# A change to a kernel

A Trainium2 kernel in raw Bass. Each change is traced through the code before it is run; then its result is given, and at the end why.

## The inputs

The reference program's inputs, by name, type and shape:

~~~text
x: float32 [16, 64, 512]
ctx_4096: float32 [16, 64, 512]
mask_1x1xSxS2_ff0: float32 [1, 1, 64, 64]
L0_xattn_Wq: float32 [512, 4096]
L0_xattn_Wk: float32 [512, 512]
L0_xattn_Wv: float32 [512, 512]
L0_xattn_Wo: float32 [4096, 512]
L0_ffn_base_W: float32 [512, 512]
L0_ffn_gate_W: float32 [28, 512]
L0_ffn_lora_A: float32 [28, 8, 512]
L0_ffn_lora_B: float32 [28, 512, 8]
L1_xattn_Wq: float32 [4096, 512]
L1_xattn_Wk: float32 [1024, 512]
L1_xattn_Wv: float32 [1024, 512]
L1_xattn_Wo: float32 [512, 4096]
L1_xattn_q_norm_w: float32 [128]
L1_xattn_k_norm_w: float32 [128]
L1_ffn_W_base: float32 [512, 512]
L1_ffn_gate_W: float32 [8, 512]
L1_ffn_A: float32 [8, 8, 512]
L1_ffn_B: float32 [8, 512, 8]
L2_ffn_router_w: float32 [4, 512]
L2_ffn_A: float32 [4, 16, 512]
L2_ffn_B: float32 [4, 512, 16]
L3_xattn_Wq_w: float32 [512, 512]
L3_xattn_Wq_b: float32 [512]
L3_xattn_Wk_w: float32 [512, 512]
L3_xattn_Wk_b: float32 [512]
L3_xattn_fn_w: float32 [512]
L3_xattn_qn_w: float32 [512]
L3_xattn_kn_w: float32 [512]
L3_ffn_weight: float32 [512, 512]
L3_ffn_bias: float32 [512]
L3_ffn_centroids: float32 [64, 512]
L3_ffn_assignments: int32 [512]
~~~

## The kernel

This version passes the check below. Parts that the changes do not touch are left out, as marked.

~~~python
import concourse.bass as bass
from concourse import mybir
P = 128
B, S, D = 16, 64, 512
TOK = B * S
NT = TOK // P
KT = D // P
HD = 128
HQ = 4
NHG = 32 // HQ
STEPS = NHG * NT
TEMPERATURE, THRESHOLD = 0.1, 0.01
LN_SLOT = STEPS - 4
LN_EPS = 1e-5
# ... lines 15 to 44 left out
def need(eng, sem, value):
    if isinstance(value, int) and value <= 0:
        return
    eng.wait_ge(sem, value)
class Sems:
    def __init__(self, nc, layer):
        self._nc, self._layer, self._of = nc, layer, {}
    def __getitem__(self, what):
        if what not in self._of:
            self._of[what] = self._nc.alloc_semaphore(f"{self._layer}_{what}")
        return self._of[what]
def build(nc, io):
    f32, f32r, i32, u32 = mybir.dt.float32, mybir.dt.float32r, mybir.dt.int32, mybir.dt.uint32
    ALU, ACT, AX = mybir.AluOpType, mybir.ActivationFunctionType, mybir.AxisListType
    sb = lambda name, shape, dt=f32: nc.alloc_sbuf_tensor(name, [P, *shape], dt)
    ps = lambda name, shape: nc.alloc_psum_tensor(name, [P, *shape], f32)
# ... lines 61 to 69 left out
    half = lambda n: arena[:, n * 4096:(n + 1) * 4096].rearrange("p (n h c) -> p n h c", n=NT, h=2)
# ... lines 71 to 74 left out
    q_sb = sb("q_sb", [D])
    k_sb = sb("k_sb", [2 * HD])
    qT = sb("qT", [2, 2, HQ, S], f32r)
# ... lines 78 to 80 left out
    s_sb = sb("s_sb", [2 * P])
    prob = sb("prob", [D])
    pT = sb("pT", [2, D], f32r)
    oT = sb("oT", [2, HQ, P], f32r)
    xn = sb("xn", [2, D])
# ... lines 86 to 88 left out
    mv = sb("mv", [NT, 2])
    nmr = sb("nmr", [NT])
    rstd = sb("rstd", [NT])
    var_eps = sb("var_eps", [NT])
# ... lines 93 to 96 left out
    ssq = sb("ssq", [2, 5])
    ms_eps = sb("ms_eps", [2, 5])
    rms = sb("rms", [2, 5])
    mask = sb("mask", [S])
# ... lines 101 to 108 stand in the diff
    logits = sb("logits", [32])
    top = sb("top", [8])
    top_at = sb("top_at", [8], u32)
    pick = sb("pick", [2, 32])
    gate = sb("gate", [32])
    small = sb("small", [16])
    q_any = sb("q_any", [NT])
    psQ, psKV, psY = (ps(n, [D]) for n in ("psQ", "psKV", "psY"))
    psTP = ps("psTP", [2, D])
    psT, psP = psTP[:, 0], psTP[:, 1]
    psSO = ps("psSO", [3, D])
    psS, psO, psS0, psO0 = psSO[:, 0], psSO[:, 1:3], psSO[:, 0:2], psSO[:, 2]
    setup = Sems(nc, "setup")
    ld = Sems(nc, "ld")
    A = Sems(nc, "attn")
    ln_even, ln_odd = Sems(nc, "ln_even"), Sems(nc, "ln_odd")
    LNS = [ln_even, ln_odd, ln_even, ln_odd, Sems(nc, "ln_l2"), ln_odd, ln_even, ln_odd]
    out_done = nc.alloc_semaphore("out_done")
    FS = Sems(nc, "ffn")
    M, N3, C3 = Sems(nc, "m2"), Sems(nc, "a3"), Sems(nc, "c3")
    chain = nc.alloc_semaphore("dve_chain")
    var_eps_ready = nc.alloc_semaphore("var_eps_ready")
    def ln_at(ln, n):
        return sum(other is LNS[ln] for other in LNS[:ln]) * NT + n
# ... lines 133 to 144 left out
    FF = [Ffn(0, 1, 28, 8, True, 2.0, 10, 34), Ffn(1, 3, 8, 8, True, 2.0, 28, 67), Ffn(2, 5, 4, 16, False, 4.0, 31, 67)]
    WQ_DENSE = [8, 17]
    class Attn:
# ... lines 148 to 165 left out
        scale = HD ** -0.5
# ... lines 167 to 193 left out
    def slices(bank):
        return bank[:].rearrange("p (k t) -> p k t", k=KT)
# ... lines 196 to 218 left out
    def xn_slot(ln, n):
        return {5: 1, 6: 0, 7: 0}.get(ln, n % 2)
# ... lines 221 to 225 left out
        if ln in (3, 7):
# ... lines 227 to 234 left out
    def ring3(n):
        return (psKV, psS, psY)[n % 3]
# ... lines 237 to 266 left out
    def rows_of(b):
        return slice(b * S, (b + 1) * S)
# ... lines 269 to 273 left out
    def hit(n):
        return hits[:, n * 64:(n + 1) * 64]
    def kept(n):
        return stage_o[:, n] if n < 4 else stage_kv[:, n - 4] if n < 6 else stage_q[:, n - 6]
    bias_row = {"q": 0, "o": 64}
# ... lines 279 to 305 left out
    def _(sp):
# ... lines 307 to 325 left out
        for c, what in enumerate(("qn1", "kn1")):
            sp.dma_start(wqk[:, c:c + 1], io[what]).then_inc(ld["small"], 16)
        sp.dma_start(fnc[:], io["fnc"]).then_inc(ld["small"], 16)
        for half in range(2):
# ... lines 330 to 356 left out
        for what, r in (("bq3", bias_row["q"]), ("bias3", bias_row["o"])):
            for at in (r, r + 32):
                sp.dma_start(wide[at:at + 1], io[what]).then_inc(ld["vec_in"], 16)
# ... lines 360 to 374 left out
        for j, what in enumerate(("kn3", "qn3")):
            sp.dma_start(stage_o[:, j], row_of(what)).then_inc(ld["fn_in"], 16)
# ... lines 377 to 381 left out
        sp.wait_ge(LNS[5]["tr"], ln_at(5, NT))
        sp.dma_start(xn[:, 1], row_of("fn_w")).then_inc(ld["fn_in"], 16)
# ... lines 384 to 389 left out
        sp.dma_start(q_sb[0:64].bitcast(i32), io["asg"].to_broadcast([64, D])).then_inc(ld["asg_in"], 16)
# ... lines 391 to 395 left out
    def _(pool):
        g = nc.gpsimd
        g.memset(minus_half[:], -0.5).then_inc(setup["const"], 1)
        g.memset(ident[:], 0.0).then_inc(setup["const"], 1)
        pool.wait_ge(setup["const"], 2)
        g.affine_select(out=ident[:], in_=ident[:], compare_op=ALU.not_equal, fill=1.0, base=0,
                        pattern=[[-1, P]], channel_multiplier=1).then_inc(setup["const"], 1)
        def low(what, dst, stage, hi_count, done=None):
            pool.wait_ge(ld[what + "_hi"], hi_count)
            g.tensor_tensor(dst[LO], stage, dst[HI].bitcast(f32), ALU.subtract).then_inc(ld[done or what + "_lo"], 1)
        def low_ctx(half):
            for k in range(2):
                low("ctx", (ctx_part(HI, k, half), ctx_part(LO, k, half)),
                    stage_o[:, k].rearrange("p (n b t) -> p n b t", n=4, b=2), half * 4 + k + 1)
        def halves(t, *at):
            return t[(slice(None), HI, *at)], t[(slice(None), LO, *at)]
# ... lines 412 to 418 stand in the diff
                            ALU.pow).then_inc(LNS[ln]["rstd"], 1)
        def ln_norm(ln, n):
            s = LNS[ln]
            pool.wait_ge(s["rstd"], ln_at(ln, n + 1))
            need(pool, s["tr"], ln_at(ln, n))
            g.tensor_scalar(xn[:, xn_slot(ln, n)], x[:, n], mv[:, n, 0:1], rstd[:, n:n + 1], ALU.subtract,
                            ALU.mult).then_inc(s["xn"], 1)
        g.memset(ones[:], 1.0).then_inc(setup["const"], 1)
        g.iota(iota[:], [[1, 32]], base=0, channel_multiplier=0,
               allow_small_or_imprecise_dtypes=True).then_inc(setup["const"], 1)
        g.iota(row_id[:], [[0, 1]], base=0, channel_multiplier=1,
               allow_small_or_imprecise_dtypes=True).then_inc(setup["const"], 1)
        g.memset(block8[:], 1.0).then_inc(setup["const"], 1)
        groups = block8[:].rearrange("p (g e) -> p g e", e=8)
        pool.wait_ge(setup["const"], 7)
        g.affine_select(out=groups, in_=groups, compare_op=ALU.is_ge, fill=0.0, base=0,
                        pattern=[[-8, 16], [0, 8]], channel_multiplier=1).then_inc(setup["const"], 1)
        pool.wait_ge(setup["const"], 8)
        g.affine_select(out=groups, in_=groups, compare_op=ALU.is_ge, fill=0.0, base=7,
                        pattern=[[8, 16], [0, 8]], channel_multiplier=-1).then_inc(setup["const"], 1)
# ... lines 439 to 482 left out
        def power(what, n, col):
            pool.wait_ge(N3["ms_" + what], n + 1)
            g.tensor_tensor(small[:, col + 1:col + 2], small[:, col:col + 1], minus_half[:, 0:1],
                            ALU.pow).then_inc(N3["pw_" + what], 1)
# ... lines 487 to 493 left out
        for t in steps(pool, STEPS, L1.unroll, L1.lead, L1.done):
# ... lines 495 to 507 left out
            if t.t == STEPS - 2:
                low_b(FF[1], 66)
# ... lines 510 to 522 left out
        def scale_wk(k):
            if k == 1:
                pool.wait_ge(ld["wo_in"], 19 * 16)
                pool.wait_ge(ld["small"], 80)
            g.tensor_scalar(stage_o[:, k], stage_o[:, k], fnc[:, k:k + 1], None, ALU.mult).then_inc(N3["wk_scaled"], 1)
        def low_wk(k):
            low("wo", halves(wo, k), stage_o[:, k], 67 + (k or KT))
# ... lines 530 to 536 stand in the diff
            if 0 <= n - 1 < NT:
                power("k", n - 1, 4)
            if 0 <= t - 1 < NT:
                pool.wait_ge(M["kvs_hi"], t)
# ... lines 541 to 545 left out
            if 0 <= e - 2 < NT:
                ln_rstd(6, e - 2)
                ln_nmr(6, e - 2, LNS[5]["xn"])
            if 0 <= t - 1 < NT:
                pool.wait_ge(M["q_hi"], t)
                if e >= 0:
                    pool.wait_ge(FS["hid"], 2 * NT + e + 1)
                g.tensor_tensor(q_e[:, LO], q_sb[:], q_e[:, HI].bitcast(f32), ALU.subtract).then_inc(M["q_lo"], 1)
# ... lines 554 to 559 left out
        for n in range(NT):
            ln_rstd(4, n)
            pool.wait_ge(LNS[4]["rstd"], ln_at(4, n + 1))
            g.tensor_scalar(nmr[:, n:n + 1], mv[:, n, 0:1], rstd[:, n:n + 1], -1.0, ALU.mult,
                            ALU.mult).then_inc(M["nmr"], 1)
# ... lines 565 to 582 left out
        for p in range(NT + 2):
# ... lines 584 to 597 left out
            if 0 <= b < NT:
                ln_rstd(7, b)
                pool.wait_ge(LNS[7]["rstd"], ln_at(7, b + 1))
                pool.wait_ge(LNS[6]["xn"], ln_at(6, NT))
# ... lines 602 to 604 left out
    def _(pe):
        mm, tr = nc.tensor.matmul, nc.tensor.transpose
# ... lines 607 to 642 left out
        def attention(a, next_ln):
            s, keys = A, a.keys
            def scores(u):
# ... lines 646 to 655 left out
                for b in range(2):
                    for hp in range(2):
# ... lines 658 to 662 left out
                        bank, at = (psS0[:, b], hp * 2 * keys) if a.index == 0 else (psS, (hp * 2 + b) * 2 * keys)
# ... lines 664 to 694 left out
            def kv_proj(st):
# ... lines 696 to 704 left out
                if st.static and a.index == 0 and st.t < NT:
                    half = st.t // 4
# ... lines 707 to 863 left out
        def experts(f, n):
# ... lines 865 to 870 left out
            for j in range(f.parts):
                passes = ((HI, HI), (HI, LO)) if f.stacked else PASSES
                for i, (hl, wl) in enumerate(passes):
                    if f.dense:
                        out, rows = by_eight(ring3(n)[:]), b_rows(f, wl, j)
                    else:
                        out, rows = halves_of(psKV[:]), b2_rows(wl)
# ... lines 878 to 934 left out
        def value_product(u):
# ... lines 936 to 938 left out
            if u == 0:
                pe.wait_ge(FS["hidT_lo"], 2 * NT)
# ... lines 941 to 946 left out
        def norm6_transpose(n):
            def free():
# ... lines 949 to 956 left out
                if n == 6:
                    pe.wait_ge(FS["hidT_lo"], 3 * NT)
            ln_transpose(6, n, free)
        def middle_step(t):
# ... lines 961 to 965 left out
            if 0 <= t - 4 < NT:
                def free():
                    if t == 4:
                        pe.wait_ge(FS["hid"], 2 * NT)
# ... lines 970 to 992 left out
            if 0 <= t - 2 < NT:
                u = t - 2
                pe.wait_ge(s["y"], u + 1)
                need(pe, s["x_add"], u)
                if u == 0:
                    pe.wait_ge(FS["x_add"], 2 * NT - 2)
                for c in range(KT):
                    i = tr(psY[:, c * P:(c + 1) * P], y_T[:, c * P:(c + 1) * P], ident[:])
                i.then_inc(s["y_tr"], 1)
# ... lines 1002 to 1009 stand in the diff
                pe.wait_ge(s["qT_lo"], n + 1)
                pe.wait_ge(s["kT_lo"], min(n + 2, NT))
                need(pe, s["exp"], n)
                for k in range(KT):
                    for i, (ql, kl) in enumerate(PASSES):
                        m = mm(psO[:, 0, 0:2 * P].rearrange("p (n b c) -> p n b c", n=2, b=2), qT3[:, ql, k, :],
                               kT3_pair(kl, n, k), start=k == 0 and i == 0, stop=k == KT - 1 and i == 2)
                m.then_inc(s["scores"], 1)
            def q_transpose(n):
                pe.wait_ge(s["q_sb"], n + 1)
# ... lines 1020 to 1023 left out
                for k in range(KT):
                    i = tr(psT[:, k * P:(k + 1) * P], q_sb[:, k * P:(k + 1) * P], ident[:])
# ... lines 1026 to 1040 left out
            def p_transpose(n):
# ... lines 1042 to 1045 left out
                tr(psO[:, 1, 0:P], s_sb[:, 0:P], ident[:]).then_inc(s["p_tr"], 1)
# ... lines 1047 to 1053 left out
            def similarity(n):
                pe.wait_ge(LNS[next_ln]["lo"], ln_at(next_ln, n + 1))
                if n == 0:
                    pe.wait_ge(ld["wkv_lo"], 33)
                    pe.wait_ge(FS["hid"], 3 * NT)
# ... lines 1059 to 1064 left out
            def dense(n, first=0, last=KT):
# ... lines 1066 to 1078 left out
                if last == KT:
                    add_bias(dense_bank(n)[:], "o").then_inc(C3["dense"], 1)
# ... lines 1081 to 1086 left out
            for p in range(NT):
# ... lines 1088 to 1111 left out
                if p < 4:
                    if p == 0:
                        pe.wait_ge(FS["x_add"], 3 * NT)
# ... lines 1115 to 1119 left out
                if 0 <= d:
                    dense(d)
# ... lines 1122 to 1126 left out
            dense(NT - 4, 0, 3)
            p_transpose(NT - 2)
            dense(NT - 4, 3, KT)
# ... lines 1130 to 1132 left out
            dense(NT - 3, 0, 2)
            norm_transpose(NT - 2)
            dense(NT - 3, 2, 3)
            p_transpose(NT - 1)
            dense(NT - 3, 3, KT)
            attend(NT - 1)
            similarity(NT - 2)
            dense(NT - 2, 0, 3)
            norm_transpose(NT - 1)
            dense(NT - 2, 3, KT)
            similarity(NT - 1)
            dense(NT - 1, 0, 2)
# ... lines 1145 to 1151 stand in the diff
            mm(psT[:], s_sb[0:64, 0:P], prob[0:64, :], start=True, stop=True).then_inc(C3["rows"], 1)
            dense(NT - 1, 3, KT)
        def idle_products(count):
            for _ in range(count):
                mm(psKV[:, 0:P], ident[:], ident[:], start=True, stop=True)
        pe.wait_ge(setup["const"], 3)
# ... lines 1158 to 1163 left out
        for t in range(NT + 3):
            ffn_step(FF[0], 2, t)
        attention(L1, 3)
        for t in range(NT + 3):
            ffn_step(FF[1], 4, t)
            if t == NT - 1:
                hidden_transpose(FF[1], NT - 1)
# ... lines 1171 to 1173 left out
            elif t >= NT:
# ... lines 1175 to 1179 left out
    def _(act):
        copy = lambda o, i: nc.scalar.activation(o, i, ACT.Copy)
        def ln_hi(ln, n):
            s = LNS[ln]
            act.wait_ge(s["tr"], ln_at(ln, n + 1))
            copy(lat_all(HI, n), slices(ln_bank(ln, n))).then_inc(s["hi"], 1)
        def high(what, dst, stage, in_count):
            act.wait_ge(ld[what + "_in"], in_count)
            copy(dst, stage).then_inc(ld[what + "_hi"], 1)
        def first_wq(k):
            act.wait_ge(ld[f"slot{k}"], 16)
            copy(wq[:, HI, k], stage_q[:, k]).then_inc(ld["wq_hi"], 1)
# ... lines 1192 to 1209 left out
        def hidden_hi(f, n):
# ... lines 1211 to 1213 left out
            copy(hidT(f, n)[0:f.rows, HI, 0:f.parts],
                 hid_bank(f, n)[0:f.rows].rearrange("p (j t) -> p j t", t=P)).then_inc(s["hidT_hi"], 1)
# ... lines 1216 to 1218 left out
        def attention(a, next_ln):
            s, keys = A, a.keys
            def squares(st):
                n = st.res(2)
                act.wait_ge(s["wq_used"], st.t * 4 + 4)
                for h in range(HQ):
                    i = nc.scalar.activation(junk_q[h], q_bank(st)[:, h * HD:(h + 1) * HD], ACT.Square,
                                             accum_out=ssq[:, n, h:h + 1])
# ... lines 1227 to 1237 left out
            def exps(u):
# ... lines 1239 to 1241 left out
                for j in range(4):
                    at = slice(j * keys, (j + 1) * keys)
                    if a.rms:
                        e = nc.scalar.activation(prob[:, at], s_sb[:, at], ACT.Exp,
                                                 bias=neg_mx[:, j:j + 1], scale=1.0, accum_out=sums[:, j:j + 1])
                    else:
                        e = nc.scalar.activation(prob[:, at], wide[:, at], ACT.Exp,
                                                 bias=neg_mx[:, j:j + 1], scale=a.scale,
                                                 accum_out=sums[:, j:j + 1])
# ... lines 1251 to 1259 left out
            def kT_hi(st):
                act.wait_ge(s["k_tr"], a.kv_n(st) + 1)
                if a.rms:
                    nc.scalar.activation(a.kT[:, st.res(a.ring), HI], psKV[:, 0:HD], ACT.Identity,
                                         scale=wqk[:, 2:3]).then_inc(s["kT_hi"], 1)
                    return
                copy(a.kT[:, st.res(a.ring), HI], psKV[:, 0:2 * keys]).then_inc(s["kT_hi"], 1)
            def kv_read(st):
                act.wait_ge(s["kv"], a.kv_n(st) + 1)
                need(act, s["k_tr"], a.kv_n(st))
                if a.rms:
                    need(act, s["ms"], rms_at(st.t - 2))
                    nc.scalar.activation(junk_k, psKV[:, 0:HD], ACT.Square,
                                         accum_out=ssq[:, st.res(2), 4:5]).then_inc(s["squares"], 1)
# ... lines 1274 to 1422 left out
        def after0(t):
            if t < 8:
                hl, k = t // 4, t % 4
                copy(ctxT[:, hl, k].rearrange("p (n b t) -> p n b t", n=NT, b=2),
                     hT[:, hl, k, :, 0:4:3, :].bitcast(f32)).then_inc(setup["ctxT"], 1)
            if 4 <= t < 8:
                act.wait_ge(setup["ctxT"], t + 1)
                high_wq1(9, t - 4)
            if t == 7:
                act.wait_ge(FS["gate_a"], NT)
                high_wkv(5)
        def ctx_exp(n):
            act.wait_ge(ld[f"slot{n % 4}"], (n // 4 + 2) * 16)
            nc.scalar.activation(xn[:, 0], stage_q[:, n % 4], ACT.Square,
                                 accum_out=sq_rf[:, n:n + 1]).then_inc(N3["f_sq"], 1)
            act.wait_ge(M["k_max"], n + 1)
            nc.scalar.activation(stage_q[:, n % 4], stage_q[:, n % 4], ACT.Exp, bias=neg_mx[:, n % 4:n % 4 + 1],
                                 scale=1.0, accum_out=sums[:, n % 4:n % 4 + 1]).then_inc(M["e"], 1)
        def wk_hi(k):
            act.wait_ge(N3["wk_scaled"], k or KT)
            copy(wo[:, HI, k], stage_o[:, k]).then_inc(ld["wo_hi"], 1)
        def after1(t):
            if t == 3:
                act.wait_ge(ld["vec_in"], 64)
                act.wait_ge(ld["vec_zero"], 1)
                for r in bias_row.values():
# ... lines 1449 to 1455 stand in the diff
                act.wait_ge(LNS[3]["tr"], ln_at(3, NT))
            if 4 <= t < 6:
                ctx_exp(t - 4)
            if t == NT + 2:
                act.wait_ge(FS["experts"], 2 * NT)
                wk_hi(0)
            if t == 8:
                act.wait_ge(FS["gate_a"], 2 * NT)
                high_wkv(15, 136)
                high("wkv", b2_rows(HI), stage_kv[:, :, 2 * P:4 * P], 16 * 16)
        def ln_norm_act(ln, n):
            act.wait_ge(M[f"nmr{ln}"], n + 1)
# ... lines 1468 to 1473 stand in the diff
        def eT_hi(n):
            act.wait_ge(M["e_tr"], n + 1)
            need(act, M["kv"], n)
            copy(eT[:, HI], slices(psE)).then_inc(M["eT_hi"], 1)
        def kvs_hi(n):
            act.wait_ge(M["kvs"], n + 1)
            need(act, M["out"], n - 1)
            copy(kvs_r[:, n % 2, HI, 0:P], kvs).then_inc(M["kvs_hi"], 1)
        def k_squares(n):
# ... lines 1483 to 1485 left out
            nc.scalar.activation(junk_3, k_in, ACT.Square, accum_out=small[:, 7:8]).then_inc(N3["k_sq"], 1)
        def middle_step(t):
            s, f, e, n = M, FF[2], t - 5, t - 9
# ... lines 1489 to 1492 left out
            if t < NT:
                eT_hi(t)
            if t == 1:
# ... lines 1496 to 1501 stand in the diff
                nc.scalar.activation(q_sb[:], x[:, t - 1], ACT.Exp, bias=nmr[:, t - 1:t],
                                     scale=rstd[:, t - 1:t]).then_inc(s["q_exp"], 1)
            if 0 <= t - 4 < NT:
# ... lines 1505 to 1509 left out
            if 0 <= t - 1 < NT:
                act.wait_ge(s["q_exp"], t)
                need(act, s["out"], t - 1)
                copy(q_e[:, HI], q_sb[:]).then_inc(s["q_hi"], 1)
# ... lines 1514 to 1517 left out
            if t in (10, 11):
                act.wait_ge(ld["wo_in"], 20 * 16)
                for k in range(2 * (t - 10), 2 * (t - 10) + 2):
                    copy(wq[:, HI, k], stage_o[:, k]).then_inc(ld["wq_hi"], 1)
# ... lines 1522 to 1527 left out
        def cross_attention(next_ln):
            s = N3
            def f_hi(n):
                act.wait_ge(s["f"], n + 1)
                need(act, s["attend"], n - 1)
                copy(f_rs[n % 2][:, HI], stage_q[:, n % 3]).then_inc(s["f_hi"], 1)
            def qT_hi(n):
                act.wait_ge(s["q_tr"], n + 1)
                need(act, s["scores"], n)
                copy(qT3[:, HI], slices(psT)).then_inc(s["qT_hi"], 1)
            def exps(n):
                act.wait_ge(s["neg_max"], n + 1)
                need(act, s["p_tr"], n)
                for b in range(2):
                    rows = slice(b * S, (b + 1) * S)
                    i = nc.scalar.activation(s_sb[rows, b * S:(b + 1) * S], own_scores(n, b), ACT.Exp,
                                             bias=small[rows, 10:11], scale=small[rows, 9:10],
                                             accum_out=small[rows, 11:12])
                i.then_inc(s["exp"], 1)
            def pT_hi(n):
                act.wait_ge(s["p_tr"], n + 1)
                need(act, s["attend"], n)
                copy(pT3[:, HI], psO[:, 1, 0:P]).then_inc(s["pT_hi"], 1)
            def q_read(n):
                act.wait_ge(s["q"], n + 1)
                need(act, s["q_tr"], n)
                copy(q_sb[:], psQ[:]).then_inc(s["q_sb"], 1)
                need(act, s["ms_q"], n)
                act.wait_ge(s["k_sq"], min(n + 4, NT))
                nc.scalar.activation(junk_3, psQ[:], ACT.Square, accum_out=small[:, 8:9]).then_inc(s["q_sq"], 1)
            def hit_exps(n):
                act.wait_ge(C3["neg_max"], n + 1)
                need(act, C3["hits"], n)
                nc.scalar.activation(hit_exp[:], psS[:, 0:64], ACT.Exp, bias=small[:, 13:14],
                                     scale=1.0 / TEMPERATURE, accum_out=small[:, 14:15]).then_inc(C3["exp"], 1)
            for p in range(NT + 3):
# ... lines 1564 to 1569 stand in the diff
                    k_squares(p + 3)
                if 0 <= a < NT:
                    qT_hi(a)
                if 0 <= b < NT:
# ... lines 1574 to 1585 left out
                if p == 0:
                    act.wait_ge(FS["gate_a"], 3 * NT)
# ... lines 1588 to 1591 left out
                if p in (3, 4):
                    ln_hi(next_ln, c)
                    f_hi(a)
                if p < 3:
# ... lines 1596 to 1601 stand in the diff
                    if p == 0:
                        act.wait_ge(s["k"], 4)
                    high("wo", w3(HI, p), stage_o[:, p], 21 * 16)
                if 0 <= c < NT:
                    hit_exps(c)
        act.wait_ge(A["wo_used"], STEPS * 4)
        for t in range(NT + 3):
            ffn_step(FF[0], 2, t)
# ... lines 1610 to 1612 left out
        for t in range(NT + 3):
            ffn_step(FF[1], 4, t)
# ... lines 1615 to 1621 left out
    def _(dve):
        V = nc.vector
# ... lines 1624 to 1630 left out
        def link(instruction):
            dve.wait_ge(chain, mark(instruction))
# ... lines 1633 to 1636 left out
        def ln_stats(ln, n):
            s = LNS[ln]
            link(V.bn_stats(bn[:, n % 2], x[:, n]))
            V.bn_aggr(mv[:, n], bn[:, n % 2]).then_inc(s["var"], 1)
# ... lines 1641 to 1643 left out
        def low_ctx(half):
            for k in range(2, KT):
                dve.wait_ge(ld["ctx_hi"], half * 4 + k + 1)
                sub_hi(ctx_part(LO, k, half), stage_o[:, k].rearrange("p (n b t) -> p n b t", n=4, b=2),
                       ctx_part(HI, k, half)).then_inc(ld["ctx_lo_v"], 1)
        def ln_norm(ln, n):
            s = LNS[ln]
            dve.wait_ge(s["rstd"], ln_at(ln, n + 1))
            need(dve, s["tr"], ln_at(ln, n if ln in (4, 5) else n - 1))
            V.tensor_scalar(xn[:, xn_slot(ln, n)], x[:, n], mv[:, n, 0:1], rstd[:, n:n + 1], ALU.subtract,
                            ALU.mult).then_inc(s["xn"], 1)
        def ln_lo(ln, n):
            s = LNS[ln]
            dve.wait_ge(s["hi"], ln_at(ln, n + 1))
            sub_hi(lat_all(LO, n), slices(ln_bank(ln, n)), lat_all(HI, n)).then_inc(s["lo"], 1)
        def hidden_lo(f, n):
            dve.wait_ge(FS["hidT_hi"], f.done + n + 1)
            if f.stacked:
                sub_hi(hidT(f, n)[f.rows:f.b_rows, HI, 0], hid_bank(f, n)[0:f.rows],
                       hidT(f, n)[0:f.rows, HI, 0]).then_inc(FS["hidT_lo"], 1)
                return
            sub_hi(hidT(f, n)[0:f.rows, LO, 0:f.parts], hid_bank(f, n)[0:f.rows].rearrange("p (j t) -> p j t", t=P),
                   hidT(f, n)[0:f.rows, HI, 0:f.parts]).then_inc(FS["hidT_lo"], 1)
        def gates(f, t, u=None, next_ln=None, head=False, found=None):
            s, done, E, R = FS, f.done, f.E, f.R
            def hid():
                need(dve, s["hid_tr"], done + t)
                by_expert = lambda ap: ap.rearrange("p (e r) -> p e r", e=E)
                V.scalar_tensor_tensor(by_expert(hid_src(f, t)), by_expert(gate_bank(f, t)[:, E:f.width]), small[:, 3:4],
                                       gate[:, 0:E].unsqueeze(2).to_broadcast([P, E, R]), ALU.mult,
                                       ALU.mult).then_inc(s["hid"], 1)
            def gates_of_logits():
                dve.wait_ge(chain, mark(V.tensor_scalar(small[:, 2:3], small[:, 1:2], 1.0, 1.0 / f.scale, ALU.add, ALU.mult)))
                shares = mark(V.reciprocal(small[:, 3:4], small[:, 2:3]))
                link(V.scalar_tensor_tensor(pick[:, 1, 0:E], iota[:, 0:E], top_at[:, 1:2],
                                            small[:, 1:2].to_broadcast([P, E]), ALU.is_equal, ALU.mult))
                dve.wait_ge(chain, shares)
                link(V.scalar_tensor_tensor(gate[:, 0:E], iota[:, 0:E], top_at[:, 0:1], pick[:, 1, 0:E], ALU.is_equal, ALU.add))
            adds = u is not None
            if found:
                dve.wait_ge(s["exp"], done + t + 1)
                dve.wait_ge(chain, found)
                gates_of_logits()
                hid()
                return
            if f.index == 0 and t == 0:
                dve.wait_ge(setup["const"], 6)
            dve.wait_ge(s["gate_a"], done + t + 1)
            values = gate_bank(f, t)[:, 0:E]
            if E < 8:
                link(V.tensor_copy(logits[:, 0:E], values))
                values = logits[:, 0:8]
            V.max(top[:], values).then_inc(s["top"], 1)
            if adds:
                dve.wait_ge(s["x_add"], done + u + 1)
                stats = mark(V.bn_stats(bn[:, u % 2], x[:, u]))
            dve.wait_ge(s["top"], done + t + 1)
            found = mark(V.max_index(top_at[:], top[:], values))
            if adds:
                dve.wait_ge(chain, stats)
                V.bn_aggr(mv[:, u], bn[:, u % 2]).then_inc(LNS[next_ln]["var"], 1)
            if head:
                return found
            dve.wait_ge(s["exp"], done + t + 1)
            dve.wait_ge(chain, found)
            gates_of_logits()
            hid()
        def attention(a, next_ln):
# ... lines 1712 to 1787 left out
            def x_add(w):
                n = w.res(NT)
                dve.wait_ge(s["wo_used"], w.c * 4 + 4)
                V.tensor_tensor(x[:, n], x[:, n], psY[:], ALU.add).then_inc(s["x_add"], 1)
# ... lines 1792 to 1812 left out
            for t in steps(dve, STEPS, a.unroll, a.lead, a.done):
# ... lines 1814 to 1898 left out
                if a.index == 0 and t.static and t.t < NT:
                    if t.t == 0:
                        low_ctx(1)
                        dve.wait_ge(ld["small"], 80)
                        link(V.tensor_tensor(wqk[:, 2:3], wqk[:, 0:1], wqk[:, 1:2], ALU.mult))
# ... lines 1904 to 1908 left out
            x_add(before)
            oT_lo(last)
            last_stats(before)
            hidden_lo(FF[a.index], 0)
            ln_lo(next_ln, 5)
            ln_norm(next_ln, 6)
            gates(FF[a.index], 1)
            x_add(last)
            hidden_lo(FF[a.index], 1)
            last_stats(last)
        col = lambda c: small[:, c:c + 1]
        def mean_square(what, n, src, dst):
            dve.wait_ge(N3[what + "_sq"], n + 1)
            V.tensor_scalar(col(dst), col(src), 1.0 / D, RMS_EPS3, ALU.mult, ALU.add).then_inc(N3["ms_" + what], 1)
        def features(n):
            if n == 0:
                dve.wait_ge(ld["fn_in"], 48)
# ... lines 1926 to 1935 stand in the diff
        def ffn_step(f, next_ln, t):
            u, norms = t - 2, norms_of(f, t)
            adds = 0 <= u < NT
# ... lines 1939 to 1949 left out
            if t == 2:
                gates(f, t)
# ... lines 1952 to 1954 left out
                stats_after(f, next_ln, u)
            elif 2 < t < NT:
                gates(f, t, u, next_ln)
            elif adds:
                stats_after(f, next_ln, u)
            if norms and t >= NT:
                ln_lo(next_ln, t - 3)
            if t == 3:
                ln_lo(f.ln, NT - 1)
            if f.index == 0 and t == 3:
# ... lines 1965 to 1972 stand in the diff
                    link(V.tensor_copy(kvs_r[:, j, HI, P:P + GRP], block8[:, 0:P:8]))
# ... lines 1974 to 1981 stand in the diff
                            negate=True).then_inc(M["k_max"], 1)
        def k_read(n):
            if n == 0:
# ... lines 1985 to 1988 left out
            V.scalar_tensor_tensor(halves_of(k_in), halves_of(k_bank(n)), rf[:, n:n + 1],
                                   stage_kv[:, :, 2 * P:4 * P], ALU.mult, ALU.add).then_inc(N3["k_in"], 1)
# ... lines 1991 to 2000 left out
        def value_norm(u):
            heads_of = lambda ap: ap.rearrange("p c (h e) -> p c h e", e=8)
            dve.wait_ge(M["out"], u + 1)
            link(V.reciprocal(r_sum.rearrange("p (c h) -> p c h", c=KT), out_T[:, :, P:P + GRP]))
            need(dve, M["y_tr"], u)
            V.tensor_tensor(heads_of(y_T.rearrange("p (c t) -> p c t", c=KT)), heads_of(out_T[:, :, 0:P]),
                            r_sum.rearrange("p (c h) -> p c h", c=KT).unsqueeze(3).to_broadcast([P, KT, GRP, 8]),
                            ALU.mult).then_inc(M["y"], 1)
        def eT_lo(n):
            dve.wait_ge(M["eT_hi"], n + 1)
            sub_hi(eT[:, LO], slices(psE), eT[:, HI]).then_inc(M["eT_lo"], 1)
        def middle_step(t):
            s, f, e, n = M, FF[2], t - 5, t - 9
            if t < 5:
                eT_lo(t)
            if t == 1:
# ... lines 2017 to 2023 stand in the diff
                dve.wait_ge(s["kv"], t)
                link(V.reciprocal(small[:, 12:13], sums[:, (t - 1) % 4:(t - 1) % 4 + 1]))
                need(dve, s["kvs_lo"], t - 1)
                own = 0 if t < NT else P
                V.scalar_tensor_tensor(kvs, psK2[:, own:own + P], small[:, 12:13], block8[:], ALU.mult,
# ... lines 2029 to 2043 stand in the diff
                experts_add(f, e - 1)
            if 0 <= t - 4 < NT:
                ln_lo(5, t - 4)
            if t == 7:
                dve.wait_ge(N3["f_sq"], NT)
                V.tensor_scalar(ms_rf, sq_rf, 1.0 / D, RMS_EPS3, ALU.mult, ALU.add).then_inc(N3["ms_f"], 1)
# ... lines 2050 to 2063 left out
            if t == 6:
                dve.wait_ge(ld["vec_hi"], 1)
                for r in bias_row.values():
                    lo = slice(r + 32, r + 33)
                    i = sub_hi(pT[lo, 0], wide[lo], pT[lo, 1])
                i.then_inc(ld["vec_lo"], 1)
        def cross_attention(next_ln):
            s = N3
            def x_add(n):
                dve.wait_ge(s["attend"], n + 1)
                V.tensor_tensor(x[:, n], x[:, n], psY[:], ALU.add).then_inc(s["x_add"], 1)
            def row_max(n):
                dve.wait_ge(s["scores"], n + 1)
                for b in range(2):
                    rows = slice(b * S, (b + 1) * S)
# ... lines 2079 to 2081 left out
            def qT_lo(n):
                dve.wait_ge(s["qT_hi"], n + 1)
                sub_hi(qT3[:, LO], slices(psT), qT3[:, HI]).then_inc(s["qT_lo"], 1)
            def q_scale(n):
                dve.wait_ge(s["pw_q"], n + 1)
                link(V.tensor_scalar(col(9), col(1), D ** -0.5, None, ALU.mult))
            def normalise(n):
                dve.wait_ge(s["exp"], n + 1)
                link(V.reciprocal(col(12), col(11)))
                V.tensor_scalar(s_sb[:, 0:P], s_sb[:, 0:P], col(12), None, ALU.mult).then_inc(s["prob"], 1)
            def pT_lo(n):
                dve.wait_ge(s["pT_hi"], n + 1)
                sub_hi(pT3[:, LO], psO[:, 1, 0:P], pT3[:, HI]).then_inc(s["pT_lo"], 1)
            def hit_max(n):
                dve.wait_ge(C3["sim"], n + 1)
                link(V.tensor_reduce(mx[:, 1:2], psS[:, 0:64], AX.X, ALU.max))
                V.tensor_scalar(small[:, 13:14], mx[:, 1:2], -1.0 / TEMPERATURE, None, ALU.mult).then_inc(C3["neg_max"], 1)
            def hits_of(n):
                dve.wait_ge(C3["exp"], n + 1)
                link(V.reciprocal(small[:, 15:16], small[:, 14:15]))
                V.tensor_scalar(hit(n), hit_exp[:], small[:, 15:16], THRESHOLD, ALU.mult, ALU.is_gt).then_inc(C3["hits"], 1)
                dve.wait_ge(C3["hits"], n + 1)
                link(V.tensor_reduce(q_any[:, n:n + 1], hit(n).bitcast(f32), AX.X, ALU.max))
            def keep(n):
                dve.wait_ge(C3["dense"], n + 1)
                V.scalar_tensor_tensor(kept(n), dense_bank(n)[:], q_any[:, n:n + 1], x[:, n], ALU.mult,
                                       ALU.add).then_inc(C3["kept"], 1)
            for p in range(NT + 3):
                a, b, c, d = p - 1, p - 2, p - 3, p - 4
# ... lines 2111 to 2119 stand in the diff
                    k_read(p + 3)
                if 0 <= d - 1 < NT - 1 and p != NT + 1:
                    keep(d - 1)
                if 0 <= b < NT:
# ... lines 2124 to 2135 left out
                if p == NT + 1:
                    keep(d - 1)
                    dve.wait_ge(ld["asg_in"], 16)
                    V.tensor_scalar(prob[0:64], q_sb[0:64].bitcast(i32), row_id[0:64], None, ALU.is_equal)
# ... lines 2140 to 2159 left out
                if 0 <= b < NT:
                    x_add(b)
                    dve.wait_ge(s["x_add"], b + 1)
                    ln_stats(next_ln, b)
# ... lines 2164 to 2166 left out
                    hit_max(c)
                if 0 <= c < NT:
                    hits_of(c)
        def clustered():
# ... lines 2171 to 2177 stand in the diff
                    dve.wait_ge(s["dense"], NT)
                    V.scalar_tensor_tensor(kept(n), dense_bank(n)[:], q_any[:, n:n + 1], x[:, n], ALU.mult,
                                           ALU.add).then_inc(s["kept"], 1)
                dve.wait_ge(s["kept"], max(n + 1, NT - 1))
# ... lines 2182 to 2195 left out
        for t in range(NT + 3):
            ffn_step(FF[0], 2, t)
        attention(L1, 3)
        for t in range(NT + 3):
            ffn_step(FF[1], 4, t)
# ... lines 2201 to 2265 left out
~~~

## The check

Each version is built for the chip and then run in the instruction-level simulator with its race detector on. The run must end, and the outputs must be finite and agree with the reference within bounds. A version can fail by a data race, a semaphore race, a deadlock, NaN or inf, wrong values, a read of memory that it has not written, or a refusal by the build. The simulator fills memory that was never written with NaN and refuses most reads of bytes that still belong to an earlier tile.

## Change 1, to the kernel above

~~~diff
--- before.py
+++ after.py
@@ -101,8 +101,9 @@
     wqk = sb("wqk", [3])
     fnc = sb("fnc", [KT])
     wide = sb("wide", [D])
-    ones = sb("ones", [P])
-    ones_r = sb("ones_r", [P], f32r)
+    ones = sb("ones", [1])
+    ones_r = sb("ones_r", [2], f32r)
+    bias_of = sb("bias_of", [2, P], f32r)
     iota = sb("iota", [32])
     row_id = sb("row_id", [1])
     block8 = sb("block8", [P])
@@ -412,7 +413,8 @@
         eps_added = [0]
         def ln_rstd(ln, n):
             pool.wait_ge(LNS[ln]["var"], ln_at(ln, n + 1))
-            g.tensor_scalar(var_eps[:, n:n + 1], mv[:, n, 1:2], LN_EPS, None, ALU.add).then_inc(var_eps_ready, 1)
+            scale = 1.0 / D ** 3 if ln in (5, 6) else 1.0
+            g.tensor_scalar(var_eps[:, n:n + 1], mv[:, n, 1:2], scale, LN_EPS, ALU.mult, ALU.add).then_inc(var_eps_ready, 1)
             eps_added[0] += 1
             pool.wait_ge(var_eps_ready, eps_added[0])
             g.tensor_tensor(rstd[:, n:n + 1], var_eps[:, n:n + 1], minus_half[:, 0:1],
@@ -530,7 +532,7 @@
         def ln_nmr(ln, n, before):
             pool.wait_ge(LNS[ln]["rstd"], ln_at(ln, n + 1))
             pool.wait_ge(before, n + 1 if ln == 5 else ln_at(5, n + 1))
-            g.tensor_scalar(nmr[:, n:n + 1], mv[:, n, 0:1], rstd[:, n:n + 1], -1.0, ALU.mult,
+            g.tensor_scalar(nmr[:, n:n + 1], mv[:, n, 0:1], rstd[:, n:n + 1], -1.0 / D, ALU.mult,
                             ALU.mult).then_inc(M[f"nmr{ln}"], 1)
         def middle_step(t):
             e, n = t - 5, t - 9
@@ -1002,8 +1004,7 @@
             if 0 <= e - 3 < NT:
                 norm6_transpose(e - 3)
         def add_bias(bank, what):
-            rows = slice(bias_row[what], bias_row[what] + 33)
-            return mm(bank, ones_r[rows, :], pT[rows, 0, :], start=False, stop=True)
+            return mm(bank, bias_of[:, bias_row[what] // 64], pT[:, 0, :], start=False, stop=True)
         def cross_attention(next_ln):
             s = N3
             def scores(n):
@@ -1145,7 +1146,7 @@
             pe.wait_ge(C3["hits"], NT)
             pe.wait_ge(s["exp"], NT)
             for n in range(NT):
-                m = mm(psO[0:64, 0, 0:2], hit(n), ones_r[:, 0:2], start=n == 0, stop=n == NT - 1)
+                m = mm(psO[0:64, 0, 0:2], hit(n), ones_r[:], start=n == 0, stop=n == NT - 1)
             m.then_inc(C3["count"], 1)
             dense(NT - 1, 2, 3)
             pe.wait_ge(C3["sel"], 1)
@@ -1449,7 +1450,6 @@
                     copy(pT[r:r + 1, 0], wide[r:r + 1])
                     i = copy(pT[r + 32:r + 33, 1], wide[r + 32:r + 33])
                 i.then_inc(ld["vec_hi"], 1)
-                copy(ones_r[:], ones[:]).then_inc(setup["ones_r"], 1)
             if 4 <= t < 7:
                 wk_hi(t - 3)
             if t == 4:
@@ -1468,6 +1468,14 @@
             need(act, LNS[ln]["tr"], ln_at(ln, n))
             nc.scalar.activation(xn[:, xn_slot(ln, n)], x[:, n], ACT.Identity, bias=nmr[:, n:n + 1],
                                  scale=rstd[:, n:n + 1]).then_inc(LNS[ln]["xn"], 1)
+        def deviations(ln, n):
+            if ln == 5:
+                act.wait_ge(M["x_add"], n + 1)
+            else:
+                act.wait_ge(FS["x_add"], 2 * NT + n + 1)
+            need(act, LNS[ln]["tr"], ln_at(ln, n))
+            nc.scalar.activation(xn[:, xn_slot(ln, n)], x[:, n], ACT.Square, bias=mv[:, n, 0:1], scale=-float(D),
+                                 accum_out=mv[:, n, 1:2]).then_inc(LNS[ln]["var"], 1)
         def kT_hi(n):
             act.wait_ge(N3["k_tr"], n + 1)
             copy(kT3(HI, n), kT_bank(n).rearrange("p (k b t) -> p k b t", k=KT, b=2)).then_inc(N3["kT_hi"], 1)
@@ -1496,6 +1504,10 @@
                 hidden_hi(FF[1], NT - 1)
             if 1 <= t <= 4:
                 kvs_hi(t - 1)
+            if 0 <= e - 2 < NT:
+                deviations(6, e - 2)
+            if 0 <= t - 3 < NT:
+                deviations(5, t - 3)
             if 0 <= t - 1 < NT:
                 act.wait_ge(s["nmr"], t)
                 need(act, s["q_lo"], t - 1)
@@ -1564,6 +1576,7 @@
                 a, b, c = p - 1, p - 2, p - 3
                 if p == 0:
                     hidden_hi(FF[2], NT - 1)
+                    deviations(6, NT - 2)
                 if 1 < c < NT:
                     ln_norm_act(7, c)
                 if 1 <= p < 3:
@@ -1596,6 +1609,8 @@
                     ln_hi(6, 5 + p)
                 if p < NT:
                     q_read(p)
+                if p == 0:
+                    deviations(6, NT - 1)
                 if p < 2:
                     ln_norm_act(6, 6 + p)
                 if p < KT:
@@ -1926,10 +1941,14 @@
             dve.wait_ge(ld[f"slot{n % 3}"], (n // 3 + 4) * 16)
             V.scalar_tensor_tensor(stage_q[:, n % 3], stage_q[:, n % 3], rf[:, n:n + 1], xn[:, 1], ALU.mult,
                                    ALU.mult).then_inc(N3["f"], 1)
+        def add_and_sum(n, bank):
+            return V.scalar_tensor_tensor(x[:, n], bank[:], 1.0, x[:, n], ALU.mult, ALU.add, accum_out=mv[:, n, 0:1])
         def experts_add(f, n):
             dve.wait_ge(FS["experts"], f.done + n + 1)
-            bank = ring3(n) if f.dense else psKV
-            V.tensor_tensor(x[:, n], x[:, n], bank[:], ALU.add).then_inc(FS["x_add"], 1)
+            if f.dense:
+                V.tensor_tensor(x[:, n], x[:, n], ring3(n)[:], ALU.add).then_inc(FS["x_add"], 1)
+            else:
+                add_and_sum(n, psKV).then_inc(FS["x_add"], 1)
         def stats_after(f, next_ln, n):
             dve.wait_ge(FS["x_add"], f.done + n + 1)
             ln_stats(next_ln, n)
@@ -1965,8 +1984,7 @@
                 ln_norm(next_ln, 0)
                 for b in range(2):
                     empty = p_stack(b, LO)[rows_of(1 - b)]
-                    link(V.tensor_scalar(empty.rearrange("p (a c) -> p a c", a=2),
-                                         ones[rows_of(1 - b)].unsqueeze(1).to_broadcast([S, 2, P]), 0.0, None, ALU.mult))
+                    link(V.tensor_scalar(empty, ones[rows_of(1 - b)].to_broadcast([S, 2 * P]), 0.0, None, ALU.mult))
             if f.index == 1 and t == 3:
                 dve.wait_ge(setup["const"], 9)
                 for j in range(2):
@@ -1974,8 +1992,10 @@
             if f.index == 1 and 3 <= t < 6:
                 ctx_max(t - 3)
             if f.index == 1 and t == 2:
-                V.tensor_scalar(slices(pT[:, 0]), ones[:].unsqueeze(1).to_broadcast([P, KT, P]), 0.0, None,
-                                ALU.mult).then_inc(ld["vec_zero"], 1)
+                for half, compare in enumerate((ALU.is_lt, ALU.is_ge)):
+                    V.tensor_scalar(bias_of[:, half], row_id[:].to_broadcast([P, P]), 64.0, None, compare)
+                V.tensor_scalar(ones_r[:], ones[:].to_broadcast([P, 2]), 1.0, None, ALU.mult)
+                V.tensor_scalar(pT[:, 0], ones[:].to_broadcast([P, D]), 0.0, None, ALU.mult).then_inc(ld["vec_zero"], 1)
         def ctx_max(n):
             dve.wait_ge(ld[f"slot{n % 4}"], (n // 4 + 2) * 16)
             V.tensor_reduce(neg_mx[:, n % 4:n % 4 + 1], stage_q[:, n % 4], AX.X, ALU.max,
@@ -2017,7 +2037,7 @@
                 link(V.memset(logits[:, f.E:8], -3e38))
             if 0 <= t - 3 < NT:
                 dve.wait_ge(s["y_tr"], t - 2)
-                V.tensor_tensor(x[:, t - 3], x[:, t - 3], psY[:], ALU.add).then_inc(s["x_add"], 1)
+                add_and_sum(t - 3, psY).then_inc(s["x_add"], 1)
             if 0 <= e - 1 < NT:
                 hidden_lo(f, e - 1)
             if 0 <= t - 1 < NT:
@@ -2029,15 +2049,12 @@
                                        ALU.mult).then_inc(s["kvs"], 1)
             if 0 <= n - 1 < NT:
                 k_norm(n - 1)
-            if 0 <= t - 3 < NT:
-                dve.wait_ge(s["x_add"], t - 2)
-                ln_stats(5, t - 3)
             if 5 <= t < NT:
                 eT_lo(t)
             if t == NT:
                 value_norm(t - 2)
             if 0 <= e < NT:
-                gates(f, e, e - 2 if e > 1 else None, 6)
+                gates(f, e)
             if 0 <= t - 2 < NT and t != NT:
                 value_norm(t - 2)
             if 0 <= e - 1 < NT:
@@ -2111,9 +2128,7 @@
                 if p == 0:
                     hidden_lo(FF[2], NT - 1)
                     k_norm(3)
-                    stats_after(FF[2], 6, NT - 2)
                     experts_add(FF[2], NT - 1)
-                    stats_after(FF[2], 6, NT - 1)
                     dve.wait_ge(FS["hid_tr"], 3 * NT)
                     link(V.memset(s_sb[:, 0:P], 0.0))
                 if 1 <= p < 3:
@@ -2171,7 +2186,7 @@
             s = C3
             dve.wait_ge(s["count"], 1)
             link(V.tensor_scalar(small[0:64, 0:1], psO[0:64, 0, 0:1], 0.5, None, ALU.is_ge))
-            V.tensor_scalar(s_sb[0:64, 0:P], ones[0:64, :], small[0:64, 0:1], None, ALU.mult).then_inc(s["sel"], 1)
+            V.tensor_scalar(s_sb[0:64, 0:P], ones[0:64].to_broadcast([64, P]), small[0:64, 0:1], None, ALU.mult).then_inc(s["sel"], 1)
             dve.wait_ge(s["rows"], 1)
             for n in range(NT):
                 if n == NT - 1:
~~~

### Trace

1. The diff, in order.
- `ones` shrinks to [1], `ones_r` to [2], and `bias_of` [2, P] f32r is new.
- Pool `ln_rstd`: scale 1/D³ for LN 5 and 6, then + LN_EPS.
- Pool `ln_nmr`: factor -1.0/D.
- PE `add_bias`: `bias_of` over all partitions with `pT[:, 0, :]`. The count matmul reads `ones_r[:]`.
- ACT: the `ones_r` copy and its `setup["ones_r"]` increment go. `deviations(ln, n)` is new, touching `xn`, `mv` and semaphores `tr` and `var`. It is called in `middle_step` for (6, e-2) and (5, t-3), and at cross-attention p == 0 for (6, 6) and (6, 7).
- DVE: `add_and_sum` puts the row sum in `mv[:, n, 0]`. The stats of LN 5 and 6 go. Zero fills of `empty` and `pT`, and the build of `bias_of`/`ones_r`, change. `sel` uses a broadcast `ones`.

2. Arithmetic. `mv[:, n, 0]` = Σx = D·mean. ACT computes func(scale·in + bias), by the Trainium skill's ScalarE page, so here (−D·x + D·mean)² = D²(x−mean)². Its sum is D³·var, and 1/D³ restores var before LN_EPS is added. nmr = Σx·rstd·(−1/D) = −mean·rstd. `ln_nmr` is named only with LN 5 and 6 (`n + 1 if ln == 5 else ln_at(5, n + 1)`); LN 4 has its own line with -1.0 and still has bn statistics. The values agree.

3. Bias operand. `row_id` is 0..127. `is_lt` 64 gives one on rows 0..63 for half 0, and `is_ge` gives rows 64..127 for half 1. `bias_row` // 64 gives 0 and 1. `pT[:, 0]` is zeroed, then rows 0 and 64 take the high part and rows 32 and 96 the low part. The product over 128 rows therefore sums high and low once. `row_id` is ready by const 6, for which DVE waited at FF[0], t == 0. The last DVE write increments `vec_zero`, ACT waits for it before `vec_hi`, and DVE makes `vec_lo` after that. The PE wait is left out. Both operands are f32r in SBUF, with K = 128 and N = 512, one bank. Nothing wrong appears here.

4. The shrunk `ones`. Its printed readers are the `empty` fill, the `pT` fill, `ones_r` and `sel`, all now broadcast from one column. The `ones_r` written by DVE is 1.0 in [P, 2], matching output `0:2`. The ACT increment of `setup["ones_r"]` is gone; any wait on it would stand in omitted lines, so it is not decided here.

5. Does `mv` race? For LN 5 tile n, DVE writes `mv[:, n, 0]` after `y_tr` n+1, which needs `out`, then `q_hi`, then `q_exp`, which waits for `nmr` n+1, so Pool's LN 4 reads are over. ACT reads the sum after `M["x_add"]` n+1, and Pool reads both columns after `var`. For LN 6 the expert result of tile n depends on its LN 5 norm, hence on the Pool reads. These close.

6. `var` has two incrementing engines. LN 5 shares `ln_odd` with 1, 3 and 7. `ln_at(5, n)` = 16 + n and `ln_at(7, n)` = 24 + n. DVE's first LN 7 statistic comes after `experts_add(FF[2], 7)` in DVE order, which needs tile 7 normalised by LN 5 and so its ACT `var`. The phases do not mix.

7. The wait in `deviations`: `need(act, LNS[ln]["tr"], ln_at(ln, n))`. For LN 6, `LNS[6]` is `ln_even`; indices 0 and 2 precede it, so `ln_at(6, n)` = 16 + n. Tile n's deviations wait until LN 6 tiles 0..n-1 have all been transposed. `ln_hi` confirms the count: it waits for `ln_at(ln, n + 1)` to read tile n's transpose.

8. First trips in `middle_step`. At t = 7, e = 2: `deviations(6, 0)` waits for `FS["x_add"]` 17, made by DVE at its step 6 (e-1 = 0), and tr ≥ 16, already reached through LN 2. At t = 8: x_add 18 and tr ≥ 17. PE makes that with `norm6_transpose(e - 3)` = tile 0 at the end of its step 8. The ACT norm of tile 0 must precede; its line is omitted. For LN 5, `deviations(5, 1)` at t = 4 needs tr 17, from the transpose of tile 0 at PE step 4, and the norm call is likewise omitted. Whether these placements hold cannot be settled from the printed lines.

9. Last trips, where the norm calls are printed. The regular pattern puts e-2 = 5 at t = 12 and tile 6 at p == 0. ACT at p == 0 runs in this order:
- `hidden_hi(FF[2], NT - 1)`, then `deviations(6, NT - 2)`: tile 6, tr ≥ 22, so tiles 0..5 transposed.
- `ln_hi(6, 5 + p)`: tile 5, also tr ≥ 22.
- `q_read(0)`.
- `if p == 0: deviations(6, NT - 1)`: tile 7, tr ≥ `ln_at(6, 7)` = 23.
- `if p < 2: ln_norm_act(6, 6 + p)`: tile 6.

10. Can tr reach 23 before `ln_norm_act(6, 6)`? The 23rd increment is the transpose of LN 6 tile 6, whose input is `xn[:, 0]` as normalised by exactly that call. `ln_norm_act` ends with `.then_inc(LNS[ln]["xn"], 1)`, and it stands after the blocked wait on the same ACT stream. The body of `ln_transpose` is omitted. Could PE transpose tile 6 without waiting for `xn`? It would then read `xn` before the norm wrote it, a race in the version that passes, so the transpose has to wait for xn = 23.

11. Can another engine supply the norm or the missing count? The printed LN 6 norms for tiles 6 and 7 are ACT's alone, at p = 0 and p = 1. Other users of `ln_even` are LN 0 and 2, complete long before and already counted in the 16. `ln_norm_act(6, 6)` itself waits only for tr ≥ 22, and the old code therefore had no cycle: DVE made both statistics without consulting `tr`.

12. The cycle is thus: ACT in `deviations(6, 7)` waits for tr 23; PE's transpose of tile 6 waits for xn 23; xn 23 comes from ACT's next call. `FS["x_add"]` 24 is not part of it, since DVE makes that after the experts of tile 7. Slot 0 holds no live tile 6 data at that point, so the `tr` bound is one higher than the new position allows, but it is what the code waits for.

13. Remaining places. `add_and_sum` has one PSUM and one SBUF tensor input plus an immediate, which the PSUM page permits (at most one tensor input from PSUM). `deviations` writes its squares to SBUF. Removing `stats_after` removes DVE waits on its own x_add and `chain`; the `var` increments are replaced one for one.

14. Weighing. Arithmetic, bias rows and `mv` ordering hold. The wait for 23 ahead of the norm that leads to 23 blocks on every schedule, with no dependence on timing. The omitted LN 5 and `setup["ones_r"]` lines could only add an earlier stop of the same kind. The forecast is a deadlock at the start of the cross attention.

Verdict before the run: it deadlocks (chance of passing: 4 in 100).

### Result

The version deadlocked.

~~~text
DeadlockException: Deadlock detected!
simulate(): machine quiescent with 9 timeline(s) still parked — deadlock:
  Core 0: PE waits for DVE, DVE waits for ACT, ACT waits for PE.
  The program has branches, so an instruction said to be still to come may never run.
  Core 0: PE is stuck at I-12410 (EventSemaphore, just before kernel.py:1002): m2_y (Sem202) is 7 and must be >= 8. DVE I-22702 (TensorTensor, kernel.py:2026) would add 1, but comes 10 instructions after I-22687, where DVE is stuck.
  Core 0: DVE is stuck at I-22687 (EventSemaphore, just before kernel.py:1691): ffn_exp (Sem240) is 20 and must be >= 21. ACT I-17669 (Activation, kernel.py:1219) would add 1, but comes 4 instructions after I-17662, where ACT is stuck; 3 more instructions would add to it.
  Core 0: ACT is stuck at I-17662 (Activation, kernel.py:1477): ln_even_tr (Sem168) is 17 and must be >= 18. PE I-12420 (Matmult, kernel.py:616) would add 1, but comes 9 instructions after I-12410, where PE is stuck; 6 more instructions would add to it.
  Core 0: SP is stuck at I-223 (DMACopy, kernel.py:384): ln_odd_tr (Sem127) is 22 and must be >= 24. PE I-12430 (Matmult, kernel.py:616) would add 1, but comes 16 instructions after I-12410, where PE is stuck; 9 more instructions would add to it.
  Core 0: PL is stuck at I-1104 (TensorScalarPtr, kernel.py:417): ln_odd_va
~~~

## Trying a fix

Kernel line 1477 is the `Square` in `deviations`. ACT needs ln_even_tr 18 = `ln_at(6, 2)`, so it is at t = 9, e = 4. PE makes that count with `norm6_transpose(1)`, which ends its step 9, but it waits for m2_y 8. DVE makes that in `value_norm(7)`, after `gates(f, 4)`, which needs ffn_exp 21, and that comes later in ACT's step. Step 8 left this placement open; steps 9 to 12 name the same slip at p == 0, where 23 is awaited. The Pool line is cut after ln_odd_va. The added `need` protects slot 0 only because the unused squares go there. LN 6 needs scratch outside `xn`: `q_sb` between its uses, and `junk_3` for tile 7, since `q_read(0)` has then filled `q_sb`. Moving the calls could stall Pool instead.

~~~diff
--- before.py
+++ after.py
@@ -1472,9 +1472,18 @@
             if ln == 5:
                 act.wait_ge(M["x_add"], n + 1)
+                need(act, LNS[ln]["tr"], ln_at(ln, n))
+                squares_out = xn[:, xn_slot(ln, n)]
             else:
                 act.wait_ge(FS["x_add"], 2 * NT + n + 1)
-            need(act, LNS[ln]["tr"], ln_at(ln, n))
-            nc.scalar.activation(xn[:, xn_slot(ln, n)], x[:, n], ACT.Square, bias=mv[:, n, 0:1], scale=-float(D),
+                if n < NT - 1:
+                    act.wait_ge(M["q_lo"], min(n + 6, NT))
+                    squares_out = q_sb[:]
+                else:
+                    act.wait_ge(N3["q_sq"], 1)
+                    squares_out = junk_3
+            nc.scalar.activation(squares_out, x[:, n], ACT.Square, bias=mv[:, n, 0:1], scale=-float(D),
                                  accum_out=mv[:, n, 1:2]).then_inc(LNS[ln]["var"], 1)
+            if ln == 6:
+                act.wait_ge(LNS[ln]["var"], ln_at(ln, n + 1))
         def kT_hi(n):
             act.wait_ge(N3["k_tr"], n + 1)
~~~

LN 6 no longer waits for its own transposes before its statistics, so both placements lose their cycle. At step t = n + 7, `q_lo` min(n + 6, NT) comes from Pool's previous steps and ends the reads of `q_sb`. The wait on `var` orders the scratch writes before later ACT writes. No space is added. Left-out aliases of `q_sb` or `junk_3`, and an LN 5 or `setup["ones_r"]` wait that the first stop hid, are the remaining risks. Chance of passing: 69 in 100.

The patched version passed the check.

The pass confirms the cure: LN 6 statistics no longer wait on LN 6 transposes, and the change is kept (simulator only, not run on a chip). The new `var` wait holds ACT until each LN 6 square ends. `deviations(5, n)` keeps its `tr` wait, and the run completed with it. `junk_3` is declared in left-out lines, so its use was partly a guess.

## Why change 1 failed

The rule comes from the code and the message: an engine's stream stops at an unmet wait, so that wait must not depend on anything later in the same stream. Before the change DVE made these statistics without any `tr` wait; and one step earlier `if t == NT: value_norm(t - 2)` stood before `gates`. The Trainium skill's page on debugging hangs names unsatisfiable waits as a cause, so a chip would hang too.

The trace in hindsight. The outcome and the waiting line were right, but the place was wrong. Steps 10 and 12 rested the verdict on a later cycle, `deviations(6, 7)` before `ln_norm_act(6, 6)`, which the run never reached. The patched version removes that wait as well, so no run tested that cycle.

Step 14 is false in its forecast of "a deadlock at the start of the cross attention": the stop is in `middle_step`.

Step 8 checked LN 6 for tiles 0 and 1, and LN 5 for tile 1, and left the placements open. It did not go on to t = 9, where the printed `gates` precedes `value_norm`. Step 10 inferred the `xn` wait in the left-out body of `ln_transpose`. Step 4 left open unseen waits on `setup["ones_r"]`; the patched version keeps that removal and passes, which closes the doubt in the simulator.

To carry over. When work moves to another engine and brings a wait with it, follow that wait through every pipeline step, including the one where a special case such as `t == NT` stops applying, and check that the awaited increment needs nothing issued later on the waiting engine.
